# A change to a kernel

A Trainium2 kernel in raw Bass. Each change is traced through the code before it is run; then its result is given, and at the end why.

## The inputs

The reference program's inputs, by name, type and shape:

~~~text
L0_attn_x: float32 [2, 1024, 128]
L0_attn_miu_x: float32 [1, 1, 128]
L0_attn_lambda_: float32 [5, 1, 1, 128]
L0_attn_A_lora: float32 [128, 160]
L0_attn_B_lora: float32 [5, 32, 128]
L0_attn_td_miu: float32 [1, 1, 128]
L0_attn_td_A: float32 [128, 64]
L0_attn_td_B: float32 [64, 128]
L0_attn_u: float32 [2, 64]
L0_attn_Wr: float32 [128, 128]
L0_attn_Wk: float32 [128, 128]
L0_attn_Wv: float32 [128, 128]
L0_attn_Wg: float32 [128, 128]
L0_attn_Wo: float32 [128, 128]
L0_attn_gn_gamma: float32 [128]
L0_attn_gn_beta: float32 [128]
L0_ffn_router_w: float32 [128, 16]
L0_ffn_w1: float32 [16, 128, 256]
L0_ffn_b1: float32 [16, 256]
L0_ffn_w2: float32 [16, 256, 128]
L0_ffn_b2: float32 [16, 128]
L0_c: float32 [2, 128]
L0_wmod: float32 [128, 768]
L1_attn_Wq: float32 [128, 512]
L1_attn_Wk: float32 [128, 512]
L1_attn_Wv: float32 [128, 512]
L1_attn_Wo: float32 [512, 128]
L1_ffn_gate_w: float32 [8, 128]
L1_ffn_w1: float32 [8, 128, 704]
L1_ffn_w2: float32 [8, 704, 128]
L1_ffn_w3: float32 [8, 128, 704]
L1_c: float32 [2, 128]
L1_wmod: float32 [128, 768]
~~~

## The kernel

This version passes the check below. Parts that the changes do not touch are left out, as marked.

~~~python
from contextlib import ExitStack
import numpy as np
import concourse.bass as bass
from concourse import mybir
F32 = mybir.dt.float32
I32 = mybir.dt.int32
U32 = mybir.dt.uint32
ALU = mybir.AluOpType
ACT = mybir.ActivationFunctionType
AX = mybir.AxisListType
P = 128
BATCH, SEQ, C = 2, 1024, 128
CHUNKS = SEQ // P
TILES = BATCH * CHUNKS
LN_EPS = 1e-5
RW_HEADS, RW_DIM = 2, 64
LORA = 32
MIXES = 5
TD_RANK = 64
LEAF = 32
# ... lines 21 to 27 left out
HL_HEADS, HL_DIM = 16, 32
GROUPS = HL_HEADS * HL_DIM // P
HPG = P // HL_DIM
# ... lines 31 to 46 left out
def shape_constants():
# ... lines 48 to 55 left out
    parts["decay_row"] = np.broadcast_to(GAMMA ** (col + 1.0), (P, P))
# ... lines 57 to 79 left out
def bass_adaln_stack(nc, t, out):
    ctx = ExitStack()
    with ctx:
# ... lines 83 to 87 left out
        def cst(name):
            a, b = CONST_AT[name]
            return const[:, a:b]
# ... lines 91 to 97 left out
        bank = [quad[:, i, :] for i in range(4)]
        bank.append(None)
        pair = ctx.enter_context(nc.psum_tensor("pair", [P, 1024], F32))
        bank[4] = ctx.enter_context(nc.psum_tensor("bank6", [P, 512], F32))
        bank.append(ctx.enter_context(nc.psum_tensor("bank7", [P, 512], F32)))
        W1 = {n: sb(f"hla_w{n}", [P, HL_HEADS * HL_DIM]) for n in "qkv"}
        W1["o"] = sb("hla_wo", [P, GROUPS, C])
        s_w1 = sem("s_w1")
        blank = sb("blank", [P, 2, PAY])
        s_fill = sem("s_fill1")
        t["moe1_slots"] = nc.dram_tensor("moe1_slots", (SLOTS1, PAY), F32, kind="Internal").ap()
        t["moe1_out"] = nc.dram_tensor("moe1_out", (2 * BATCH * SEQ + T1, C), F32, kind="Internal").ap()
        t["moe1_w"] = nc.dram_tensor("moe1_w", (E1_LIVE, P, EXPERT1), F32, kind="Internal").ap()
        t["moe0_slots"] = nc.dram_tensor("moe0_slots", (SLOTS, PAY0), F32, kind="Internal").ap()
# ... lines 112 to 128 left out
        with nc.cleanup_on_exit():
            setup_phase(nc, t, const, x_sb, eps_pow, mod_col, mod_row, sbw, bank, cst, W0T, s_w0, mv0, rstd0,
                        blank)
            rwkv_phase(nc, t, const, x_bc, eps_pow, mod_col, mod_row, bank, pair, cst, W0T, s_w0, mv0, rstd0, W1, s_w1,
                       s_w2, sbw[:, 0], h_all, blank, s_fill, router, s_router, gate, s_gate)
        with nc.sbuf_tensor("hT_all", [P, TILES, P], F32) as hT_all:
            with nc.cleanup_on_exit():
                expert_phase(nc, t, const, h_pay, bank + halves, cst, router, s_router, gate, gate_rows, s_gate, yt,
                             weight, s_back)
                layer1_phase(nc, t, const, x_sb, x_bc, eps_pow, sbw[:, 1], mod_col, mod_row, quad, bank, pair, cst,
                             hT_all, W1, s_w1, s_w2, s_fill, gate_rows, yt, weight, s_back, out)
# ... lines 140 to 154 left out
def setup_phase(nc, t, const, x_sb, eps_pow, mod_col, mod_row, sbw, bank, cst, W0T, s_w0, mv, rstd,
                blank):
    with ExitStack() as ctx:
# ... lines 158 to 249 left out
        def _(pe):
            pe.wait_ge(s_silu, 3)
            pe.wait_ge(s_wmod, 16)
            for layer in range(2):
                for n, part in enumerate((0, 1, 3, 4)):
                    at = (layer * 4 + n) * 2
                    last = pe.matmul(bank[0][:, at:at + 2], wmod[:, layer, part * C:(part + 1) * C],
                                     silu_c[:, layer, :], start=True, stop=True)
            last.then_inc(s_cols, 1)
            for layer in range(2):
                for g, part in enumerate((2, 5)):
                    for b in range(BATCH):
                        at = (g * 2 + b) * C
                        pe.matmul(bank[1 + layer][:, at:at + C], silu_c[:, layer, b:b + 1].to_broadcast([P, P]),
                                  wmod[:, layer, part * C:(part + 1) * C], start=True, stop=True)
                for k, part in enumerate((3, 4)):
                    for b in range(BATCH):
                        at = (k * 2 + b) * C
                        last = pe.matmul(bank[3 + layer][:, at:at + C], silu_c[:, layer, b:b + 1].to_broadcast([P, P]),
                                         wmod[:, layer, part * C:(part + 1) * C], start=True, stop=True)
                last.then_inc(s_rows, 1)
def rwkv_phase(nc, t, const, x_bc, eps_pow, mod_col, mod_row, bank, pair, cst, W0T, s_w0, mv, rstd, W1, s_w1, s_w2, sbw,
               h_all, blank, s_fill, router, s_router, gate, s_gate1):
    with ExitStack() as ctx:
# ... lines 274 to 329 left out
        s_r = sem("s_r")
        s_k = sem("s_k")
        s_tot = sem("s_tot")
        s_rc = sem("s_rc")
        s_leafmm = sem("s_leafmm")
        s_prod = sem("s_prod")
        s_leaf = sem("s_leaf")
        s_att = sem("s_att")
        s_off = sem("s_off")
        s_ktT = sem("s_ktT")
        s_ktm = sem("s_ktm")
        s_kv = sem("s_kv")
        s_state = sem("s_state")
        s_gn = sem("s_gn")
        s_grs = sem("s_grs")
        s_yn = sem("s_yn")
        s_zt = sem("s_zt")
        s_z = sem("s_z")
        s_zg = sem("s_zg")
        s_o = sem("s_o")
        s_gate = sem("s_gate")
        s_gated = sem("s_gated")
        s_gT = sem("s_gT")
        s_iter = sem("s_iter")
        h_bc = h_all.rearrange("p (b c) n -> p b c n", b=BATCH)
        nst = sb("nst", [P, BATCH, 6])
        nmv = sb("nmv", [P, BATCH, 2])
        nrstd = sb("nrstd", [P, BATCH])
        s_nst, s_nrstd, s_nmod = sem("s_nst"), sem("s_nrstd"), sem("s_nmod")
        block = ctx.enter_context(nc.Block())
        flat = "p b n -> p (b n)"
        lv = [mm for mm in range(LEVELS)]
        def halves(a, m):
            return a[:, :].rearrange("p (k h e) -> p k h e", h=2, e=1 << m)
        def per(a, m):
            return a[:, :].rearrange("p (k h) -> p k h", h=2)
        def mixed(f):
            at = N if f == 3 else 0
            return bank[(1, 2, 3, 0, 0)[f]][:, at:at + N]
        @block.sync
        def _(sp):
            sp.dma_start(router[:, :], t["L0_ffn_router_w"]).then_inc(s_router, 16)
# ... lines 372 to 378 stand in the diff
            sp.dma_start(staged[:, :, F1:F1 + TAIL1], w1[:, :, MAIN1:F1]).then_inc(s_w2, 16)
            sp.dma_start(staged[:, :, F1 + TAIL1:2 * F1], w1[:, :, 0:MAIN1]).then_inc(s_w2, 16)
            for e in range(E1_LIVE):
                sp.dma_start(t["moe1_w"][e, :, 2 * F1:2 * F1 + MAIN1].rearrange("p (f n) -> p f n", f=FULL1),
                             t["moe_w2"][e, 0:MAIN1, :].rearrange("(f p) n -> p f n", p=P)).then_inc(s_w2, 16)
            sp.dma_start(staged[0:TAIL1, :, 2 * F1 + MAIN1:],
                         t["moe_w2"][:, MAIN1:F1, :].rearrange("e p n -> p e n")).then_inc(s_w2, 16)
            sp.dma_start(staged[TAIL1:P, :, 2 * F1 + MAIN1:],
                         blank[TAIL1:P, 0:1, 0:C].to_broadcast([P - TAIL1, E1_LIVE, C])).then_inc(s_w2, 16)
            slots = t["moe1_slots"].rearrange("(q k p) n -> k p q n", k=2, p=P)
            for k in range(2):
                sp.dma_start(slots[k], blank[:, k:k + 1, :].to_broadcast([P, SLOTS1 // T1, PAY])).then_inc(s_fill, 16)
        LOADS = 16 * len(W0T)
        def start(eng, i):
            if not isinstance(i, int) or i:
                eng.wait_ge(s_state, i * 3)
            eng.wait_ge(s_gT, i + 1)
        def steps(eng, front, step, tail):
            front()
            step(0, 0, True, False)
            for j in range(0, CHUNKS // 2 - 1):
                step(j * 2 + 1, 1, True, True)
                step(j * 2 + 2, 0, True, True)
            step(CHUNKS - 1, 1, False, True)
            for part in tail:
                part(CHUNKS - 1, 1)
        @block.vector
        def _(dve):
            dve.wait_ge(s_w0, LOADS)
            dve.memset(state[:, :, :], 0.0).then_inc(s_zero, 1)
            dve.memset(att[:, :, :], 0.0).then_inc(s_zero, 1)
            dve.memset(hT[:, :, P:P + 1], 0.0).then_inc(s_zero, 1)
            dve.wait_ge(s_zero, 3)
            def norm(n):
                dve.tensor_copy(hT[:, :, 0:1], hT[:, :, P:P + 1]).then_inc(s_xn, 1)
                for b in range(BATCH):
                    dve.tensor_scalar(xn[:, b, :], x_bc[:, b, bass.ds(n, 1), :],
                                      mv[:, bass.ds(n + b * CHUNKS, 1), 0:1], rstd[:, bass.ds(n + b * CHUNKS, 1)],
                                      ALU.subtract, ALU.mult).then_inc(s_xn, 1)
            def lora_input(n):
                dve.wait_ge(s_dxa, n + 1)
                dve.scalar_tensor_tensor(out=xm[:, :, :], in0=dxa[:, :, :], scalar=miu[:, 0:1], in1=hT[:, :, 1:],
# ... lines 421 to 435 left out
            def statistics(n, q):
# ... lines 437 to 439 left out
                dve.nop(nofuse=True)
# ... lines 441 to 453 left out
            def moe_input(n, q):
# ... lines 455 to 458 left out
                dve.nop(nofuse=True)
# ... lines 460 to 527 left out
        def _(pool):
# ... lines 529 to 540 left out
            def deviation(n, q):
                pool.wait_ge(s_gn, n * 8 + 8)
                pool.nop(nofuse=True)
# ... lines 544 to 555 left out
            def moe_deviation(n, q):
                pool.wait_ge(s_nst, n * 4 + 4)
                pool.nop(nofuse=True)
# ... lines 559 to 587 left out
        def _(act):
# ... lines 589 to 603 left out
            def take_k_v(n, q):
                act.wait_ge(s_proj, n * 3 + 1)
                act.activation(kls[q][0][:, :], bank[2][:, 0:N], ACT.Copy).then_inc(s_evac, 1)
                act.activation(vs[q][:, :, :], bank[2][:, N:2 * N].rearrange("p (b n) -> p b n", b=BATCH),
                               ACT.Copy).then_inc(s_evac, 1)
            def take_decay_r_g(n, q):
# ... lines 610 to 614 left out
                act.activation(rls[q][0][:, :], bank[3][:, 0:N], ACT.Copy).then_inc(s_evac, 1)
# ... lines 616 to 627 left out
            def step(i, q, prepare, tail):
                rl, kl = rls[q], kls[q]
                start(act, i)
                for m in lv:
# ... lines 632 to 635 left out
                    act.activation(halves(rl[m + 1], m)[:, :, 0], halves(rl[m], m)[:, :, 0],
                                   ACT.Copy).then_inc(s_rc, 1)
                    act.activation(halves(kl[m + 1], m)[:, :, 1], halves(kl[m], m)[:, :, 1],
                                   ACT.Copy).then_inc(s_rc, 1)
# ... lines 640 to 646 left out
                act.activation(ktm[:, :, :], bank[4][:, 0:N].rearrange("p (b n) -> p b n", b=BATCH),
                               ACT.Copy).then_inc(s_ktm, 1)
# ... lines 649 to 653 left out
                act.activation(att[0:64, :, 64:128], scores[0:64, :, 160:224], ACT.Copy).then_inc(s_off, 1)
                act.activation(att[0:32, :, 32:64], scores[0:32, :, 224:256], ACT.Copy).then_inc(s_off, 1)
                act.activation(att[64:96, :, 96:128], scores[64:96, :, 224:256], ACT.Copy).then_inc(s_off, 1)
# ... lines 657 to 660 left out
        def _(pe):
# ... lines 662 to 667 left out
            def lora(n):
                pe.wait_ge(s_xm, n + 1)
                pe.matmul(bank[1][:, 0:N], a_lora[:, 0:P], xm[:, :, :].rearrange(flat), start=True, stop=True)
                pe.matmul(bank[1][3 * LORA:4 * LORA, N:2 * N], a_lora[:, P:P + LORA], xm[:, :, :].rearrange(flat),
                          start=True, stop=True, tile_position=(0, 3 * LORA)).then_inc(s_lora, 1)
            def mix(n):
# ... lines 674 to 676 left out
                for f in range(4):
                    rows = slice(f * LORA, (f + 1) * LORA)
                    pe.matmul(mixed(f), b_pad[rows, f, :], lh[rows, :], start=True, stop=True,
                              tile_position=(f * LORA, 0))
                rows = slice(3 * LORA, 4 * LORA)
                pe.matmul(mixed(4), b_last[rows, :], lh4[rows, :], start=True, stop=True,
                          tile_position=(3 * LORA, 0)).then_inc(s_mix, 1)
# ... lines 684 to 708 left out
            def leaf_scores(slot, k_op, r_op):
                for u in range(4):
                    h, b = u // 2, u % 2
                    rows = slice(h * RW_DIM, (h + 1) * RW_DIM)
                    for k in range(4):
                        cols = slice(b * P + k * LEAF, b * P + (k + 1) * LEAF)
                        pe.matmul(pair[k * LEAF:(k + 1) * LEAF, u * 256 + slot * LEAF:u * 256 + (slot + 1) * LEAF],
                                  k_op[rows, cols], r_op[rows, cols], start=True, stop=True,
                                  tile_position=(h * RW_DIM, k * LEAF))
# ... lines 718 to 722 left out
            def keep_busy(count, of=4):
                for _ in range(count):
                    pe.matmul(bank[of][:, 0:N], cst("ident"), const[:, 0:N], start=True, stop=True)
# ... lines 726 to 730 left out
            def step(i, q, prepare, tail):
# ... lines 732 to 739 left out
                pe.nop(nofuse=True)
                leaf_scores(0, kd, rd)
                for m in (1, 2, 3, 4):
# ... lines 743 to 745 left out
                    pe.nop(nofuse=True)
# ... lines 747 to 761 left out
                pe.nop(nofuse=True)
                for b in range(BATCH):
                    for k in (0, 2):
                        s0 = b * P + k * LEAF
                        for h in range(RW_HEADS):
                            rows, at = slice(h * RW_DIM, (h + 1) * RW_DIM), (h * BATCH + b) * 256
                            pe.matmul(pair[k * LEAF:(k + 1) * LEAF, at + 224:at + 256],
                                      kl[5][rows, s0:s0 + LEAF], rl[5][rows, s0 + LEAF:s0 + 2 * LEAF], start=True,
                                      stop=True, tile_position=(h * RW_DIM, k * LEAF))
                for b in range(BATCH):
                    for h in range(RW_HEADS):
                        rows, at = slice(h * RW_DIM, (h + 1) * RW_DIM), (h * BATCH + b) * 256
                        last = pe.matmul(pair[0:64, at + 160:at + 224], kl[6][rows, b * P:b * P + 64],
                                         rl[6][rows, b * P + 64:b * P + 128], start=True, stop=True,
                                         tile_position=(h * RW_DIM, 0))
# ... lines 777 to 791 left out
                for b in range(BATCH):
                    pe.matmul(bank[5][:, b * P:(b + 1) * P], rl[7][:, b * P:(b + 1) * P], state[:, b, :],
                              start=True, stop=False, skip_group_check=True)
                    for h in range(RW_HEADS):
                        pe.matmul(bank[5][:, b * P + h * RW_DIM:b * P + (h + 1) * RW_DIM], att[:, h * BATCH + b, :],
                                  v_sb[:, b, h * RW_DIM:(h + 1) * RW_DIM], start=False, stop=True,
                                  skip_group_check=True)
                pe.wait_ge(s_ktm, i + 1)
                for b in range(BATCH):
                    last = pe.matmul(bank[5][:, N + b * P:N + (b + 1) * P], ktm[:, b, :], v_sb[:, b, :], start=True,
                                     stop=True, skip_group_check=True)
# ... lines 803 to 810 left out
def expert_phase(nc, t, const, h_pay, bank, cst, router, s_router, gate, gate_rows, s_gate, yt, weight, s_back):
    with ExitStack() as ctx:
# ... lines 813 to 832 left out
        place = sb("r_place", [P, E0, TILES])
# ... lines 834 to 866 left out
        def _(sp):
            sp.wait_ge(s_zero, 3)
            slots = t["moe0_slots"].rearrange("(q p a) n -> q p (a n)", p=P, a=8)
            for q in range(FILLS):
                sp.dma_start(slots[q], zero[:, :, :].rearrange("p a n -> p (a n)")).then_inc(s_fill, 16)
# ... lines 872 to 932 left out
        def _(act):
            for g in range(NG):
                act.wait_ge(s_xt, g + 1)
                act.activation(hT[g][:, :, :], bank[g][:, :].rearrange("p (k n) -> p k n", k=GROUP),
                               ACT.Copy).then_inc(s_ht, 1)
            act.wait_ge(s_grow, 1)
            act.activation(gate_rows[:, :, :], bank[6][:, 0:E1_LIVE * C].rearrange("p (e n) -> p e n", e=E1_LIVE),
                           ACT.Copy).then_inc(s_growc, 1)
# ... lines 941 to 1085 left out
def layer1_phase(nc, t, const, x_sb, x_bc, eps_pow, sbw, mod_col, mod_row, quad, bank, pair, cst, hT_all, W, s_w1, s_w2,
                 s_fill, gate_rows, yt, weight, s_back, out):
    with ExitStack() as ctx:
# ... lines 1089 to 1092 left out
        PER = BATCH * GROUPS
        UNITS = CHUNKS * PER
        LAST = UNITS - PER
        D = HL_DIM
        H = range(HPG)
        J = range(GROUPS)
        hT = [sb(f"h_hT{b}", [P, P]) for b in range(BATCH)]
        qk = [sb(f"h_qk{k}", [P, 2, P]) for k in range(PER)]
        vt = [sb(f"h_vt{k}", [P, P]) for k in range(PER)]
        kqt = [sb(f"h_kqt{k}", [P, 2, P]) for k in range(PER)]
        kg = [sb(f"h_kg{k}", [P, 2, P]) for k in range(PER)]
        masked = [sb(f"h_masked{k}", [P, HPG, 3 * P]) for k in range(4)]
        aT = [sb(f"h_aT{k}", [P, P]) for k in range(PER)]
        gT = [sb(f"h_gT{k}", [P, P]) for k in range(PER)]
        oT = [sb(f"h_oT{k}", [P, P]) for k in range(PER)]
        states = [sb(f"h_state{k}", [P, 3 * D]) for k in range(PER)]
        added = [sb(f"h_added{b}", [P, C]) for b in range(BATCH)]
        proj, token, left, right = pair[:, 0:512], pair[:, 512:1024], bank[4], bank[5]
        s_zero, s_hT, s_proj, s_qkv = sem("h_s_zero"), sem("h_s_hT"), sem("h_s_proj"), sem("h_s_qkv")
        s_tok, s_kqt, s_ng, s_outc = sem("h_s_tok"), sem("h_s_kqt"), sem("h_s_ng"), sem("h_s_outc")
        s_row, s_mask, s_left, s_gc, s_oc = (sem("h_s_row"), sem("h_s_mask"), sem("h_s_left"), sem("h_s_gc"),
                                             sem("h_s_oc"))
        s_right, s_ac, s_st = sem("h_s_right"), sem("h_s_ac"), sem("h_s_st")
# ... lines 1116 to 1166 left out
        r_rank, r_place, r_slot, r_gap, r_eg, r_cw = (sem("r1_rank"), sem("r1_place"), sem("r1_slot"), sem("r1_gap"),
# ... lines 1168 to 1178 left out
        token_of = [sb(f"f_token{k}", [P, 2], U32) for k in range(2)]
        yg = [sb(f"f_y{k}", [P, 2, C]) for k in range(2)]
        y_last = sb("f_y_last", [P, BATCH, C])
        cw = sb("f_cw", [P, BATCH, E])
        back = [yt[:, 0:ROUTED1 * 2, :].rearrange("p (c k) n -> p c k n", k=2), sb("f_back1", [P, ROUTED1, 2, C])]
        warm = sb("f_warm", [P, 1])
        turned = pair[:, 0:T1]
        acc = [bank[4][:, 0:P], bank[5][:, 0:P]]
        f_x = [sem(f"f_s_x{k}") for k in range(NB)]
        f_w = [sem(f"f_s_w{k}") for k in range(NB)]
        f_turn, f_xT, f_up, f_sa, f_hid = sem("f_s_turn"), sem("f_s_xT"), sem("f_s_up"), sem("f_s_sa"), sem("f_s_hid")
        f_down, f_y, f_tok, f_cw = sem("f_s_down"), sem("f_s_y"), sem("f_s_tok"), sem("f_s_cw")
        f_sent = [sem(f"f_s_sent{k}") for k in range(2)]
        f_back = [sem(f"f_s_back{b}") for b in range(BATCH)]
        f_sum, f_last, f_out, f_blank = sem("f_s_sum"), sem("f_s_last"), sem("f_s_out"), sem("f_s_blank")
        block = ctx.enter_context(nc.Block())
        hT_bc = hT_all[:, :, :].rearrange("p (b c) n -> p b c n", b=BATCH)
        def unit(i, k, d):
            return i + (k + d) // PER, (k + d) % PER
        def live(i, k, d, last=UNITS):
            return not isinstance(i, int) or 0 <= i * PER + k + d < last
        def upto(n, most):
            return min(n, most) if isinstance(n, int) else n
        def filled(i, k):
            return upto(i * PER + k + 2, UNITS + 3)
        def steps(eng, step):
            step(0, -2)
            step(0, -1)
            for i in range(2):
                for k in range(PER):
                    step(i, k)
            for n in range(0, CHUNKS - 3):
                for k in range(PER):
                    step(n + 2, k)
            for k in range(PER + 3):
                step(CHUNKS - 1, k)
        USUAL = {"stats": 3, "normalise": 4, "logits": 5, "top2": 6, "rank": 7, "slots": PER}
        LATEST = {"stats": 3, "normalise": 3, "logits": 4, "top2": 4, "rank": 5, "slots": 6}
        def routed(i, k, part):
            for m in (i - 2, i - 1, i):
                if 0 <= m < ROUTED1 and (i - 1 - m) * PER + k == (LATEST if m == ROUTED1 - 1 else USUAL)[part]:
                    return m
# ... lines 1221 to 1226 stand in the diff
            return 1 if n < 2 * NARROW1 and n % 2 else 2
        def before(n):
            return sum(halves(m) for m in range(n))
        def sent(q, n):
            return 16 * sum(halves(m) for m in range(n) if m % 2 == q)
        def entry(n):
            return WIDE1 + n // 2 if halves(n) == 1 else n // 2 if n < 2 * NARROW1 else n - NARROW1
        def up_bank(n, f):
            return quad[:, block_of(n, f) % 4, :]
        def x_of(n):
            return xT[n % 2] if n < TILES1 else xT_last
        def entering(c, b):
            return bank[b][:, 0:P] if c == 0 else proj[:, 3 * P:4 * P]
        def enters(i, k):
            return (i + 1, k - 3) if k in (3, 4) and 0 <= i < CHUNKS - 1 else None
        COUNT = (CHUNKS - 1, PER - 1)
        LATE = 3
        @block.tensor
        def _(pe):
            def enter(c, b):
                pe.wait_ge(p_xn, c * BATCH + b + 1)
                pe.transpose(entering(c, b), pxn[:, b, :], cst("ident")).then_inc(p_turn, 1)
            for _ in range(5):
                pe.matmul(bank[2][:, 0:2 * P], cst("ident"), const[:, 0:2 * P], start=True, stop=True)
# ... lines 1251 to 1257 stand in the diff
            pe.sem_inc(s_mask, 1)
            pe.sem_inc(s_gc, 1)
            pe.sem_inc(s_oc, 3)
            pe.sem_inc(s_ac, 1)
            def project(i, k):
                now = i * PER + k
                m, q = unit(i, k, 2)
                b, j = q // GROUPS, q % GROUPS
                cols = slice(j * P, (j + 1) * P)
                if j == 0:
                    pe.wait_ge(s_hT, m * BATCH + (b + 1))
                pe.wait_ge(s_qkv, (now + 3) * 2)
                if 0 <= i < CHUNKS - 1 and k in (4, 5):
                    pe.wait_ge(p_hT, (i + 1) * BATCH + k - 3)
                if enters(i, k):
                    enter(*enters(i, k))
                pe.matmul(proj[:, 0:P], W["q"][:, cols], hT[b][:, :], start=True, stop=True)
                pe.matmul(proj[:, P:2 * P], W["k"][:, cols], hT[b][:, :], start=True, stop=True)
                pe.matmul(proj[:, 2 * P:3 * P], hT[b][:, :], W["v"][:, cols], start=True,
                          stop=True).then_inc(s_proj, 1)
            def token_major(i, k):
                now = i * PER + k
                pe.wait_ge(s_kqt, upto((now + 2) * 2, UNITS * 2 + 2))
                pe.wait_ge(s_ng, upto(now + 2, UNITS + 3))
                if k % GROUPS == 3 and live(i, k, -4):
                    pe.wait_ge(s_outc, i * BATCH + (k - 3) // GROUPS)
                last = None
                if live(i, k, 1):
                    q = unit(i, k, 1)[1]
                    pe.wait_ge(s_qkv, (now + 3) * 2)
                    pe.transpose(token[:, 0:P], qk[q][:, 1, :], cst("ident"))
                    last = pe.transpose(token[:, P:2 * P], qk[q][:, 0, :], cst("ident"))
                if live(i, k, -1):
                    q = unit(i, k, -1)[1]
                    pe.wait_ge(s_gc, now + 1)
                    last = pe.transpose(token[:, 2 * P:3 * P], gT[q][:, :], cst("ident"))
                if k % GROUPS == 2 and live(i, k, -3):
                    q = unit(i, k, -3)[1]
                    pe.wait_ge(s_oc, now + 1)
                    for j in J:
                        last = pe.matmul(token[:, 3 * P:4 * P], oT[q - GROUPS + 1 + j][:, :], W["o"][:, j, :],
                                         start=(j == 0), stop=(j == GROUPS - 1))
                if last is not None:
                    last.then_inc(s_tok, 1)
            def products(i, k):
                now = i * PER + k
                pe.wait_ge(s_mask, now + 2)
                last = None
                if live(i, k, 1):
                    q = unit(i, k, 1)[1]
                    for a in range(2):
                        for h in H:
                            last = pe.matmul(quad[:, h, a * P:(a + 1) * P], qk[q][head(h), 1 - a, :],
                                             qk[q][head(h), a, :], start=True, stop=True, tile_position=(h * D, 0))
                if live(i, k, -1):
                    q = unit(i, k, -1)[1]
                    pe.wait_ge(s_ac, now + 1)
                    for h in H:
                        last = pe.matmul(quad[:, h, 2 * P:3 * P], qk[q][head(h), 0, :], aT[q][head(h), :], start=True,
                                         stop=True, tile_position=(h * D, 0))
                if last is not None:
                    last.then_inc(s_row, 1)
# ... lines 1320 to 1350 stand in the diff
                pe.nop(nofuse=True)
                pe.matmul(right[:, 232:240], cst("before"), ohs[:, :, :].rearrange("p b e -> p (b e)"), start=False,
                          stop=False, skip_group_check=True)
                pe.matmul(right[:, 232:240], cst("ones"), cum[:, :, :].rearrange("p b e -> p (b e)"), start=False,
                          stop=True, skip_group_check=True).then_inc(r_rank, 1)
            def from_chunk(i, k):
# ... lines 1357 to 1381 stand in the diff
                        pe.matmul(right[head(h), P:P + 2 * D], kqt[q][:, 0, head(h)], kg[q][:, :, head(h)],
                                  start=False, stop=True, tile_position=(0, h * D), skip_group_check=True)
                    for h in H:
                        last = pe.matmul(right[head(h), P + 2 * D:P + 3 * D], kqt[q][:, 1, head(h)],
                                         vt[q][:, head(h)], start=False, stop=True, tile_position=(0, h * D),
                                         skip_group_check=True)
                if last is not None:
                    last.then_inc(s_right, 1)
            def step(i, k):
                if live(i, k, 2):
                    project(i, k)
                if live(i, k, 1) or live(i, k, -1) or live(i, k, -3):
                    token_major(i, k)
                if (i, k) == COUNT:
                    pe.wait_ge(r_cum, ROUTED1 * 2)
                    pe.matmul(proj[:, 3 * P:3 * P + E], cst("ones"), cum[:, 0, :], start=True,
                              stop=True).then_inc(s_cnt, 1)
                if live(i, k, 1) or live(i, k, -1) or live(i, k, -2):
                    products(i, k)
                if live(i, k, 0) or live(i, k, -2):
                    from_states(i, k)
                    from_chunk(i, k)
            steps(pe, step)
            pe.wait_ge(s_mask, UNITS + 3)
            pe.wait_ge(s_ac, UNITS + 1)
            pe.wait_ge(s_oc, UNITS + 3)
            pe.wait_ge(r_place, (ROUTED1 - 1) * 2 + 1)
            def turn(n):
                pe.wait_ge(f_xT, n)
                if n < TILES1:
                    pe.wait_ge(f_x[n % NB], n // NB * 16 + 16)
                else:
                    pe.wait_ge(r_h, CHUNKS * BATCH)
                for k in range(halves(n)):
                    rows = xg[n % NB][:, k, 0:C] if n < TILES1 else pays[(CHUNKS - 1) % 2][:, k, 0, 0:C]
                    last = pe.transpose(turned[:, k * P:(k + 1) * P], rows, cst("ident"))
                last.then_inc(f_turn, 1)
            def up(n, f):
                w, s = wt[n % NB], halves(n) * P
                if f == 0:
                    pe.wait_ge(f_xT, min(n, TILES1) + 1)
                    pe.wait_ge(f_w[n % NB], n // NB * 16 + 16)
# ... lines 1424 to 1458 left out
                up(n, 5)
            down(NT - 1)
        @block.scalar
        def _(act):
            act.sem_inc(s_x, BATCH)
            def enter(c, b):
                act.wait_ge(p_turn, c * BATCH + b + 1)
                act.activation(hT_all[:, b * CHUNKS + c, :], entering(c, b), ACT.Identity, bias=mod_col[:, 1, 0, b:b + 1],
                               scale=mod_col[:, 1, 1, b:b + 1]).then_inc(p_hT, 1)
            for b in range(BATCH):
                enter(0, b)
            def step(i, k):
                now = i * PER + k
                if live(i, k, 2):
                    q = unit(i, k, 2)[1]
                    act.wait_ge(s_proj, now + 3)
                    act.activation(qk[q][:, :, :], proj[:, 0:2 * P].rearrange("p (k n) -> p k n", k=2),
                                   ACT.Copy).then_inc(s_qkv, 1)
                    act.activation(vt[q][:, :], proj[:, 2 * P:3 * P], ACT.Copy,
                                   scale=cst("decay_inv")[:, 0:1]).then_inc(s_qkv, 1)
                    if enters(i, k):
                        enter(*enters(i, k))
                if live(i, k, 1):
                    q = unit(i, k, 1)[1]
                    act.wait_ge(s_tok, filled(i, k))
                    act.activation(kqt[q][:, :, :], token[:, 0:2 * P].rearrange("p (k n) -> p k n", k=2), ACT.Copy,
                                   scale=GAMMA ** P).then_inc(s_kqt, 1)
                    act.activation(kg[q][:, 0, :], token[:, 0:P], ACT.Copy,
                                   scale=cst("decay_inv")[:, 0:1]).then_inc(s_kqt, 1)
                if live(i, k, -1):
                    q = unit(i, k, -1)[1]
                    act.wait_ge(s_tok, filled(i, k))
                    act.activation(kg[q][:, 1, :], token[:, 2 * P:3 * P], ACT.Copy, scale=-1.0).then_inc(s_ng, 1)
                if k % GROUPS == 2 and live(i, k, -3):
                    m, q = unit(i, k, -3)
                    b = q // GROUPS
                    act.wait_ge(s_tok, filled(i, k))
                    act.wait_ge(s_x, m * BATCH + (b + 1))
                    act.activation(added[b][:, :], token[:, 3 * P:4 * P], ACT.Copy,
                                   scale=cst("decay_out")[:, 0:1]).then_inc(s_outc, 1)
                if live(i, k, 0):
                    act.wait_ge(s_left, now + 1)
# ... lines 1501 to 1508 stand in the diff
            def weigh(m):
                act.wait_ge(r_gap, m + 1)
                act.activation(eg[:, :], gap[:, :], ACT.Exp).then_inc(r_eg, 1)
            steps(act, step)
            act.activation(warm[:, :], cst("ones")[:, 0:1], ACT.Silu)
            def turn(n):
                act.wait_ge(f_turn, n + 1)
                act.activation(x_of(n)[:, 0:halves(n) * P], turned[:, 0:halves(n) * P], ACT.Copy).then_inc(f_xT, 1)
            def silu(n, f):
                g, s = block_of(n, f), halves(n) * P
                act.wait_ge(f_up, g + 1)
                if g >= 3:
                    act.wait_ge(f_hid, g - 2)
                if f < FULL1:
                    act.activation(sa[g % 3][:, 0:s], up_bank(n, f)[:, 0:s], ACT.Silu).then_inc(f_sa, 1)
                else:
                    act.activation(sa[g % 3][0:TAIL1, 0:s], up_bank(n, f)[TAIL1:P, 0:s], ACT.Silu).then_inc(f_sa, 1)
            turn(0)
            for n in range(NT):
                for f in F:
                    silu(n, f)
                    if f == 3 and n < TILES1:
                        turn(n + 1)
                if n == LATE:
                    weigh(CHUNKS - 1)
        @block.vector
        def _(dve):
            for k in range(PER):
                dve.memset(states[k][:, :], 0.0).then_inc(s_zero, 1)
            for q in range(2):
                dve.memset(hid[q][TAIL1:P, FULL1, :], 0.0).then_inc(f_blank, 1)
            dve.memset(lg[:, :, :], -3.0e38).then_inc(s_zero, 1)
            dve.tensor_copy(cum[:, 0, :], cst("base4")).then_inc(s_zero, 1)
            dve.wait_ge(s_zero, PER + 2)
            dve.sem_inc(s_st, PER)
            def join(c):
                for g in (range(1) if c == 0 else range(1, 1 + BATCH)):
                    dve.wait_ge(s_back[g], 16)
                for b in range(BATCH):
                    dve.scalar_tensor_tensor(out=yt_bc[:, b, c, :], in0=yt_bc[:, b, c, :],
                                             scalar=weight[:, b * CHUNKS + c:b * CHUNKS + c + 1],
                                             in1=mod_row[:, 0, 1, b, :], op0=ALU.mult, op1=ALU.mult).then_inc(p_scaled, 1)
# ... lines 1551 to 1567 left out
            def stats(m):
# ... lines 1569 to 1572 left out
                dve.nop(nofuse=True)
# ... lines 1574 to 1592 left out
            def top2(m, count=True):
                dve.wait_ge(r_lg, m * 2 + 2)
                dve.nop(nofuse=True)
                for b in range(BATCH):
                    dve.max(mx[:, b, :], lg[:, b, :]).then_inc(r_mx, 1)
                dve.wait_ge(r_mx, m * 2 + 2)
                dve.nop(nofuse=True)
                for b in range(BATCH):
                    dve.max_index(idx[:, b, :], mx[:, b, :], lg[:, b, :]).then_inc(r_idx, 1)
                dve.tensor_tensor(gap[:, :], mx[:, :, 1], mx[:, :, 0], ALU.subtract).then_inc(r_gap, 1)
                dve.wait_ge(r_idx, m * 2 + 2)
                dve.tensor_copy(idf[:, :, :], idx[:, :, 0:2]).then_inc(r_idf, 1)
                dve.wait_ge(r_idf, m + 1)
                dve.tensor_tensor(oh[:, :, :, :],
                                  cst("iota16")[:, None, None, 0:E].to_broadcast([P, BATCH, 2, E]),
                                  idf[:, :, :, None].to_broadcast([P, BATCH, 2, E]), ALU.is_equal).then_inc(r_oh, 1)
                dve.wait_ge(r_oh, m + 1)
                if not count:
                    return
                dve.tensor_tensor(ohs[:, :, :], oh[:, :, 0, :], oh[:, :, 1, :], ALU.add).then_inc(r_ohs, 1)
                dve.wait_ge(r_ohs, m + 1)
                dve.tensor_tensor(cum[:, 1, :], cum[:, 0, :], ohs[:, 0, :], ALU.add).then_inc(r_cum, 1)
            def ranked(m):
                dve.wait_ge(r_rank, m + 1)
                dve.tensor_tensor(place[:, :, :, :], oh[:, :, :, :],
                                  right[:, 232:240].rearrange("p (b e) -> p b e", b=BATCH)[:, :, None, :]
                                  .to_broadcast([P, BATCH, 2, E]), ALU.mult).then_inc(r_place, 1)
            def slots(m):
                dve.wait_ge(r_place, m * 2 + 1)
                dve.tensor_reduce(place_of[:, :], place[:, :, :, :].rearrange("p b k e -> p (b k) e"), AX.X,
                                  ALU.add).then_inc(r_place, 1)
                dve.tensor_tensor(cum[:, 0, :], cum[:, 1, :], ohs[:, 1, :], ALU.add).then_inc(r_cum, 1)
                dve.wait_ge(r_place, m * 2 + 2)
                if m >= 2:
                    dve.wait_ge(r_sent[m % 2], m // 2 * 64)
                dve.tensor_copy(slots_of[m % 2][:, :], place_of[:, :]).then_inc(r_slot, 1)
            def weights(m):
                pay = pays[m % 2]
                dve.wait_ge(r_eg, m + 1)
                dve.tensor_scalar(den[:, :], eg[:, :], 1.0, None, ALU.add).then_inc(r_cw, 1)
                dve.wait_ge(r_cw, m * 3 + 1)
                dve.reciprocal(pay[:, :, 0, C + 1], den[:, :]).then_inc(r_cw, 1)
                dve.wait_ge(r_cw, m * 3 + 2)
                dve.tensor_tensor(pay[:, :, 1, C + 1], eg[:, :], pay[:, :, 0, C + 1], ALU.mult).then_inc(r_cw, 1)
            def step(i, k):
# ... lines 1638 to 1645 stand in the diff
                if live(i, k, -3, LAST):
                    q = unit(i, k, -3)[1]
                    dve.scalar_tensor_tensor(out=states[q][:, :], in0=states[q][:, :], scalar=GAMMA ** P,
                                             in1=right[:, P:P + 3 * D], op0=ALU.mult, op1=ALU.add).then_inc(s_st, 1)
                if m is not None:
                    slots(m)
                    weights(m)
                close = routed(i, k, "normalise") == ROUTED1 - 1 or routed(i, k, "top2") == ROUTED1 - 1
                for name, part in (("stats", stats), ("normalise", normalise), ("logits", logits), ("top2", top2)):
                    m = routed(i, k, name)
                    if m is not None and (name == "stats" or not close):
                        part(m)
                a = 0 if live(i, k, 1) else 2
                z = 3 if live(i, k, -1) else 2
                if live(i, k, 1) or live(i, k, -1):
                    dve.wait_ge(s_row, now + 2)
                    dve.tensor_tensor(masked[k % 4][:, :, a * P:z * P], quad[:, :, a * P:z * P],
                                      cst("causal")[:, None, a * P:z * P].to_broadcast([P, HPG, (z - a) * P]),
                                      ALU.mult).then_inc(s_mask, 1)
                if 0 <= i < CHUNKS - 1 and k == 1:
                    join(i + 1)
                if 0 <= i < CHUNKS - 1 and k == 2:
                    centred(i + 1)
                if close:
                    for name, part in (("normalise", normalise), ("logits", logits), ("top2", top2)):
                        if routed(i, k, name) is not None:
                            part(ROUTED1 - 1)
                if (i, k) == COUNT:
                    table()
            def table():
                wide, narrow = slice(0, WIDE1), slice(WIDE1, TILES1)
                UNIT = CAP1 // P
                dve.wait_ge(s_cnt, 1)
                dve.tensor_scalar(cnt_i[:, :], proj[0:1, 3 * P:3 * P + E], float(P - 1), None, ALU.add).then_inc(s_tab, 1)
                dve.memset(taken[:, 0:1], 0.0).then_inc(s_tab, 1)
                dve.memset(used[:, E:E + 1], 0.0).then_inc(s_tab, 1)
                dve.wait_ge(s_tab, 1)
                dve.tensor_scalar(cnt_i[:, :], cnt_i[:, :], 7, None, ALU.logical_shift_right).then_inc(s_tab, 1)
                dve.wait_ge(s_tab, 4)
                dve.tensor_scalar(pairs_i[:, :], cnt_i[:, :], 1, None, ALU.logical_shift_right).then_inc(s_tab, 1)
                dve.tensor_copy(ends[:, :], cnt_i[:, :]).then_inc(s_tab, 1)
                dve.wait_ge(s_tab, 5)
# ... lines 1688 to 1710 left out
                for part, of, size in ((wide, pair_ends, WIDE1), (narrow, ends, NARROW1)):
                    dve.tensor_tensor(le[:, part, :], of[:, None, :].to_broadcast([1, size, E]),
                                      cst("iota_tile")[0:1, part, None].to_broadcast([1, size, E]),
# ... lines 1714 to 1800 left out
        def _(pool):
# ... lines 1802 to 1818 left out
            def deviation(m):
                pool.wait_ge(r_st, m * 4 + 4)
                pool.nop(nofuse=True)
# ... lines 1822 to 1829 left out
            def payload(m):
                pay = pays[m % 2]
                pool.wait_ge(r_h, m * BATCH + BATCH)
                pool.nop(nofuse=True)
                pool.tensor_copy(pay[:, :, 1, 0:C], pay[:, :, 0, 0:C]).then_inc(r_pay, 1)
                pool.tensor_scalar(pay[:, :, :, C], pay[:, :, :, C], float(4 * P), None, ALU.add).then_inc(r_pay, 1)
            def ready(m):
# ... lines 1837 to 1839 left out
                pool.nop(nofuse=True)
# ... lines 1841 to 1914 left out
            for b in range(BATCH):
                part = slice(b * CHUNKS, b * CHUNKS + ROUTED1)
# ... lines 1917 to 1923 left out
                pool.tensor_tensor(x_sb[:, part, :], x_sb[:, part, :], back[b][:, :, 0, :], ALU.add).then_inc(f_sum, 1)
# ... lines 1925 to 2015 left out
~~~

## The check

Each version is built for the chip and then run in the instruction-level simulator with its race detector on. The run must end, and the outputs must be finite and agree with the reference within bounds. A version can fail by a data race, a semaphore race, a deadlock, NaN or inf, wrong values, a read of memory that it has not written, or a refusal by the build. The simulator fills memory that was never written with NaN and refuses most reads of bytes that still belong to an earlier tile.

## Change 1, to the kernel above

~~~diff
--- before.py
+++ after.py
@@ -372,7 +372,9 @@
             sp.dma_start(gate[:, :], t["gate_cols"]).then_inc(s_gate1, 16)
             for n in "qkv":
                 sp.dma_start(W1[n][:, :], t["L1_attn_W" + n]).then_inc(s_w1, 16)
-            sp.dma_start(W1["o"][:, :, :], t["L1_attn_Wo"].rearrange("(j p) n -> p j n", p=P)).then_inc(s_w1, 16)
+            turned_wo = t["L1_attn_Wo"].rearrange("(j p) n -> p j n", p=P)
+            sp.dma_start(W1["o"][HL_DIM:P, :, :], turned_wo[0:P - HL_DIM]).then_inc(s_w1, 16)
+            sp.dma_start(W1["o"][0:HL_DIM, :, :], turned_wo[P - HL_DIM:P]).then_inc(s_w1, 16)
             staged = t["moe1_w"].rearrange("e p n -> p e n")
             w1, w3 = t["moe_w1"].rearrange("e p n -> p e n"), t["moe_w3"].rearrange("e p n -> p e n")
             sp.dma_start(staged[:, :, 0:F1], w3).then_inc(s_w2, 16)
@@ -1221,6 +1223,8 @@
             return None
         def head(h):
             return slice(h * D, (h + 1) * D)
+        def beside(h):
+            return (h + 1) % HPG
         def block_of(n, f):
             return n * len(F) + f
         def halves(n):
@@ -1251,7 +1255,7 @@
             for b in range(BATCH):
                 enter(0, b)
             pe.wait_ge(p_hT, BATCH)
-            pe.wait_ge(s_w1, 16 * 4)
+            pe.wait_ge(s_w1, 16 * 5)
             pe.sem_inc(s_qkv, 2)
             pe.sem_inc(s_kqt, 2)
             pe.sem_inc(s_ng, 3)
@@ -1320,31 +1324,27 @@
             def from_states(i, k):
                 now = i * PER + k
                 pe.wait_ge(s_gc, upto(now + 1, UNITS + 1))
+                pe.wait_ge(s_ac, upto(now + 1, UNITS + 1))
                 pe.wait_ge(s_oc, now + 1)
-                if live(i, k, 0):
-                    pe.wait_ge(s_st, now + 1)
+                pe.wait_ge(s_st, upto(now + 6, UNITS))
+                m = routed(i, k, "slots")
+                if m is not None:
+                    pe.wait_ge(r_place, m * 2 + 1)
                 pe.nop(nofuse=True)
-                if live(i, k, 0):
-                    for h in H:
-                        pe.matmul(left[head(h), 0:P], states[k][head(h), 2 * D:3 * D], qk[k][head(h), 1, :],
-                                  start=True, stop=False, tile_position=(h * D, h * D), skip_group_check=True)
-                if live(i, k, -2):
-                    q = unit(i, k, -2)[1]
-                    for part, of in ((2, aT[q][:, :]), (1, qk[q][:, 0, :])):
+                q = unit(i, k, -2)[1]
+                for part in range(2):
+                    if live(i, k, 0):
                         for h in H:
-                            pe.matmul(left[head(h), P:2 * P], states[q][head(h), part * D:(part + 1) * D],
-                                      of[head(h), :], start=(part == 2 and not live(i, k, 0)), stop=False,
+                            pe.matmul(left[head(h), part * P:(part + 1) * P],
+                                      states[k][head(h), (0 if part else 2 * D):(D if part else 3 * D)],
+                                      qk[k][head(h), 1 - part, :], start=(part == 0), stop=False,
                                       tile_position=(h * D, h * D), skip_group_check=True)
-                if live(i, k, 0):
-                    pe.wait_ge(s_ac, now + 1)
-                    pe.wait_ge(s_st, upto(now + 6, UNITS))
-                    m = routed(i, k, "slots")
-                    if m is not None:
-                        pe.wait_ge(r_place, m * 2 + 1)
-                    pe.nop(nofuse=True)
-                    for h in H:
-                        pe.matmul(right[head(h), 0:P], states[k][head(h), 0:D], qk[k][head(h), 0, :], start=True,
-                                  stop=False, tile_position=(h * D, h * D), skip_group_check=True)
+                    if live(i, k, -2):
+                        for h in H:
+                            pe.matmul(right[head(beside(h)), 0:P],
+                                      states[q][head(h), (2 - part) * D:(3 - part) * D],
+                                      qk[q][head(h), 0, :] if part else aT[q][head(h), :], start=(part == 0),
+                                      stop=False, tile_position=(h * D, beside(h) * D), skip_group_check=True)
             def rank(m):
                 pe.wait_ge(r_ohs, m + 1)
                 pe.wait_ge(r_cum, m * 2 + 1)
@@ -1357,25 +1357,25 @@
                 new, old = masked[(k - 1) % 4], masked[(k - 3) % 4]
                 if live(i, k, 0):
                     for h in H:
-                        last = pe.matmul(left[head(h), 0:P], vt[k][:, head(h)], new[:, h, P:2 * P], start=False,
+                        pe.matmul(left[head(h), 0:P], vt[k][:, head(h)], new[:, h, P:2 * P], start=False,
+                                  stop=True, tile_position=(0, h * D), skip_group_check=True)
+                    for h in H:
+                        last = pe.matmul(left[head(h), P:2 * P], kg[k][:, 0, head(h)], new[:, h, 0:P], start=False,
                                          stop=True, tile_position=(0, h * D), skip_group_check=True)
-                if live(i, k, -2):
-                    q = unit(i, k, -2)[1]
-                    for h in H:
-                        pe.matmul(left[head(h), P:2 * P], vt[q][:, head(h)], new[:, h, 2 * P:3 * P], start=False,
-                                  stop=False, tile_position=(0, h * D), skip_group_check=True)
-                    for h in H:
-                        last = pe.matmul(left[head(h), P:2 * P], kg[q][:, 1, head(h)], old[:, h, 0:P], start=False,
-                                         stop=True, tile_position=(0, h * D), skip_group_check=True)
-                last.then_inc(s_left, 1)
+                    last.then_inc(s_left, 1)
                 last = None
                 m = routed(i, k, "rank")
                 if m is not None:
                     rank(m)
-                if live(i, k, 0):
+                if live(i, k, -2):
+                    q = unit(i, k, -2)[1]
                     for h in H:
-                        last = pe.matmul(right[head(h), 0:P], kg[k][:, 0, head(h)], new[:, h, 0:P], start=False,
-                                         stop=True, tile_position=(0, h * D), skip_group_check=True)
+                        pe.matmul(right[head(beside(h)), 0:P], vt[q][:, head(h)], new[:, h, 2 * P:3 * P], start=False,
+                                  stop=False, tile_position=(0, beside(h) * D), skip_group_check=True)
+                    for h in H:
+                        last = pe.matmul(right[head(beside(h)), 0:P], kg[q][:, 1, head(h)], old[:, h, 0:P],
+                                         start=False, stop=True, tile_position=(0, beside(h) * D),
+                                         skip_group_check=True)
                 if live(i, k, -2, LAST):
                     q = unit(i, k, -2)[1]
                     for h in H:
@@ -1501,8 +1501,8 @@
                     act.activation(gT[k][:, :], left[:, 0:P], ACT.Copy).then_inc(s_gc, 1)
                 if live(i, k, -2):
                     q = unit(i, k, -2)[1]
-                    act.wait_ge(s_left, now + 1)
-                    act.activation(oT[q][:, :], left[:, P:2 * P], ACT.Copy).then_inc(s_oc, 1)
+                    act.wait_ge(s_right, now - 1)
+                    act.activation(oT[q][:, :], right[:, 0:P], ACT.Copy).then_inc(s_oc, 1)
                 m = routed(i, k, "rank")
                 if m is not None:
                     weigh(m)
@@ -1638,8 +1638,12 @@
                 now = i * PER + k
                 if live(i, k, -1):
                     q = unit(i, k, -1)[1]
-                    dve.wait_ge(s_right, now)
-                    dve.tensor_tensor(aT[q][:, :], right[:, 0:P], cst("decay_row"), ALU.mult).then_inc(s_ac, 1)
+                    dve.wait_ge(s_left, now)
+                    dve.wait_ge(s_gc, now + 1)
+                    dve.tensor_tensor(aT[q][:, :], left[:, P:2 * P], cst("decay_row"), ALU.mult).then_inc(s_ac, 1)
+                if live(i, k, -3):
+                    dve.wait_ge(s_right, now - 2)
+                    dve.wait_ge(s_oc, now + 1)
                 m = routed(i, k, "slots")
                 if m is not None:
                     ranked(m)
~~~

### Trace

**1. Hunks in order.**
- SP loads: the one `W1["o"]` DMA becomes two, rows 32:128 and rows 0:32, each adding 16 to `s_w1`.
- `beside(h)` is new: (h+1) mod 4.
- PE start: the `s_w1` wait goes from 64 to 80.
- `from_states`: all waits move to the top. The A product moves from `right[:,0:P]` to `left[:,P:2P]`. The output product moves from `left[:,P:2P]` to `right[:,0:P]` with heads turned by one quadrant.
- `from_chunk`: the same exchange. `s_left` rises only when unit `now` is live.
- ACT: `oT` is read from `right` after `s_right >= now-1`.
- DVE: `aT` is read from `left` after `s_left` and `s_gc`. New waits on `s_right` and `s_oc` stand under `live(-3)`.

**2. Weights.** Does the turned `W1["o"]` match the turned `oT`? Head h of group j lands on partitions 32·beside(h): heads 0,1,2 on 32:128 and head 3 on 0:32. The loads put `turned_wo[0:96]` on 32:128 and `turned_wo[96:128]` on 0:32. `token[:, 3P:4P]` contracts `oT` with `W["o"][:, j, :]` over partitions, so the sum is the same. The two destinations are disjoint and together cover all 128 rows. Three q/k/v DMAs plus two give 80, which the new wait asks for in full; that closes it.

**3. Counts.** PER = 8, UNITS = 64, LAST = 56; `now` runs from -2 to 66.
- `s_left`: one per PE step 0..63, total 64. ACT asks now+1 (1..64). DVE asks `now` for 1..64. Both are met by PE step now (ACT) or now-1 (DVE).
- `s_right`: now raised for `live(-2)`, steps 2..65, so after PE step now it is now-1, total 64. ACT asks now-1 at 2..65. DVE asks now-2 at 3..66, met by PE step now-1; at 66 it asks 64.
- `s_gc`: seed 1 plus 64. PE asks min(now+1, 65). DVE asks now+1 at 1..64, met by ACT step now-1.
- `s_oc`: seed 3, plus ACT steps 2..65, total 67. DVE at 3 asks 4 (ACT step 2); at 66 it asks 67.
- `s_ac`: seed 1 plus DVE steps 1..64, total 65; PE asks min(now+1, 65), so step 65 asks 65.
- `s_st`: seed 8 plus DVE steps 3..58, total 64. PE asks min(now+6, 64): 6 at step 0, 9 at step 3 (DVE step 3), 64 at steps 58..65.

No wait exceeds its total.

**4. Is there a cycle?** PE step now needs DVE step now's `aT` multiply and state update. DVE step now needs, before these, PE step now-1 (`s_left`, `s_right`), ACT step now-1 (`s_gc`, `s_oc`) and, on a slots step, `r_rank` from PE step now-1. ACT step now-1 needs PE step now-1, plus `s_x` and earlier `weigh` calls. `weigh(m)` stands after the `oT` copy, so DVE step now waits at most for the `weigh` of ACT step now-2. Its `r_gap` comes from `top2`, one step earlier still (6 against 7, or 4 against 5). The moved `r_place` wait asks m*2+1, which `ranked` supplies before any later DVE work. For the last routed chunk, if ROUTED1 is 7, rank is at `now` = 61 and slots at 62. Apart from ACT's own `sem_inc(s_x, BATCH)`, the `s_x` increments are in left-out Pool lines; they concern the preceding chunk's addition for the same batch, eight steps back. No printed edge points forward.

**5. Bank `left`.** Can ACT and DVE read it together, which the Trainium skill's PSUM page calls a collision even for reads? ACT's `gT` copy of PE step 0 raises `s_gc` to 2; DVE step 1 waits `s_left >= 1` and `s_gc >= 2`. It then reads. PE step 1 waits `s_gc >= 2` and `s_ac >= 2` before writing. A middle step 20 gives 21 and 21. At 64, DVE waits 64 and 65. PE does not write `left` again until `acc`, after `s_ac >= 65`. Closed by `dve.wait_ge(s_gc, now + 1)`.

**6. Bank `right`.** Its readers are ACT `oT`, the DVE state update, and DVE `ranked`. PE step 20 ends with `s_right` = 19, raised on the last matmul to that bank (state or old-masked product). ACT step 20 waits 19 and raises `s_oc` to 22. DVE step 21 waits `s_right >= 19` and `s_oc >= 22`, then runs `ranked` if due and the state update. PE step 21 waits `s_oc >= 22`, `s_st >= 27` (DVE step 21) and, if due, `r_place`. `ranked` first runs at `now` = 16, well inside `live(-3)`, so its read follows the ACT copy. After step 58 there is no state read, and the `s_oc` chain alone suffices. `acc` in the tail writes after `s_oc >= 67`.

**7. Written bits.** `left`: part 0 uses `start=True` in quadrant h, clearing that quadrant's bank; part 1 uses `start=False` on columns P:2P, where bits are clear, so it overwrites; chunk products then add. `right`: part 0 uses `start=True` in quadrant beside(h), so all four are cleared; part 1 adds to columns 0:P. Is a quadrant cleared after something was put there? Each is cleared once per step, before rank or state products. `rank` writes 232:240 with clear bits and then adds; rank steps (15 up to 61) all have `live(-2)`. State columns 128:224 are likewise first written onto clear bits. Columns do not overlap. Steps 64 and 65, without unit `now`, still get their own `start=True`.

**8. Formula and tiles.** The left operands match the removed ones: states 2D:3D with qk[1], then 0:D with qk[0]. On the right, 2D:3D with `aT`, then D:2D with qk[0], also as removed. Tile position (32h, 32·beside(h)) agrees with operand rows 32h and output partition 32·beside(h), as the TensorE page requires. Each quadrant takes one row tile among the small products, so neighbouring small products do not write one bank and quadrant from different row tiles. The following 128-row products start at row 0 and write the matching column tile. The Trainium skill does not say how a 32-row tile and a following full-height one interact; it says that matmuls complete in program order. That mixture also stood in the removed lines and is kept here with the same adjacency.

**9. SBUF reuse without the old DVE wait.** `old = masked[(k-3)%4]` is read in PE step now, and DVE step now+1 overwrites that slot. DVE waits `s_row >= now+3`, raised by a PE matmul of step now+1, and also `s_right >= now-1`, raised by or after the reading products. Closed. States of unit now-2 are read in PE step now and rewritten in DVE step now+1 after that same `s_right`. `kg[:,1]` of unit now-2 is ready by `s_ng >= now+2`; `kg[:,0]` of unit now by `s_kqt`. `oT` is consumed after `s_oc >= now+1`.

**10. Weighing.** The riskiest new access is the DVE read of `right` beside ACT's new `oT` read of the same bank. It is closed by `dve.wait_ge(s_oc, now + 1)`, and PE's rewrite by its waits on `s_oc`, `s_st` and `r_place`. Counts, clearing, head rotation and weight order all agree. What remains is the Pool's left-out part in `s_x`. A pass is forecast.

Verdict before the run: it passes the check (chance of passing: 90 in 100).

### Result

The version passed the check. It also gave the right result on a Trainium2 chip.

## Why change 1 passed

A near version failed with a data race:

~~~text
PsumBankConflict: PSUM bank conflict (core 0): Activation READ(bank7) and the earlier PE WRITE(bank7) both use PSUM bank 7, partitions 0-31, and nothing orders them: the earlier instruction is PE instruction #4961 and engine Activation is only synchronized with PE instructions through #4959.
Prior Instruction I-9364 :  PE Matmult out=[dt.float32@bank7_set+232:[[512, 128], [1, 8]]] in=[dt.float32@g_cum_set:[[8, 128], [1, 8]], dt.float32@const_set+256:[[1536, 128], [1, 128]]] start_tensor_calc=False stop_tensor_calc=True tile_size=(128, 128) tile_position=(0, 0)  update:S[r1_rank]++1
[cut]
~~~

From that version to this one:

~~~diff
--- before.py
+++ after.py
@@ -1365,4 +1365,7 @@
                     last.then_inc(s_left, 1)
                 last = None
+                m = routed(i, k, "rank")
+                if m is not None:
+                    rank(m)
                 if live(i, k, -2):
                     q = unit(i, k, -2)[1]
@@ -1374,7 +1377,4 @@
                                          start=False, stop=True, tile_position=(0, beside(h) * D),
                                          skip_group_check=True)
-                m = routed(i, k, "rank")
-                if m is not None:
-                    rank(m)
                 if live(i, k, -2, LAST):
                     q = unit(i, k, -2)[1]
@@ -1642,5 +1642,5 @@
                     dve.wait_ge(s_gc, now + 1)
                     dve.tensor_tensor(aT[q][:, :], left[:, P:2 * P], cst("decay_row"), ALU.mult).then_inc(s_ac, 1)
-                if live(i, k, -3, LAST):
+                if live(i, k, -3):
                     dve.wait_ge(s_right, now - 2)
                     dve.wait_ge(s_oc, now + 1)
~~~

The weakest place is `right`, bank 7, in late steps that still rank a chunk. ACT copies `right[:, 0:P]` to `oT` after `s_right`, which PE puts on the `last` matmul. Up to step 57 the state products (`live(i, k, -2, LAST)`) come last. From step 58 at most only the output products remain. With ROUTED1 at 7 (its definition is left out), the last rank falls at step 61.

The near version called `rank(m)` after the output products, so at such a step `s_right` sat on a matmul before rank's two. The message fits: the conflicting PE write is rank's second matmul, `update:S[r1_rank]++1`, instruction #4961, while ACT is ordered only through #4959, likely the last output product. The ACT read is likely the `oT` copy.

Here `rank(m)` precedes the output products, so `last` follows it and `s_right` covers it. The rule comes from the message, and the PSUM skill page agrees: two engines on one bank and quadrant must be ordered.

The near version also limited DVE's `s_oc` wait to `live(i, k, -3, LAST)`. At step 62 `ranked` could then read bank 7 beside ACT's copy; the message does not show this (not run). The wider `live(i, k, -3)` orders it.

The trace in hindsight. The forecast was right. Step 6 decided it: `s_right` is "raised on the last matmul to that bank (state or old-masked product)", and `ranked` follows ACT through `live(-3)`. It worked trip 20, not 61.

Step 6 is false in "After step 58 there is no state read, and the `s_oc` chain alone suffices": by the trace's own step 4, `ranked` reads `right` at 62, so PE also needs `r_place`, which it waits for.

Step 4 is false in "DVE step now waits at most for the `weigh` of ACT step now-2": on a slots step `weights(m)` waits `r_eg` from ACT step now-1, harmlessly, after the state update.

The result settles step 4's doubt over left-out `s_x` increments. Step 4 assumed ROUTED1 is 7.

To carry over. When a PSUM bank gains a reader on another engine, check in the tail steps, where the usual last matmul drops out, that the semaphore still sits on the last write to that bank. Check there too that every pair of readers stays ordered.
